# A change to a kernel

A Trainium2 kernel in raw Bass. Each change is traced through the code before it is run; then its result is given, and at the end why.

## The reference

~~~python
import numpy as np
import jax
import jax.numpy as jnp
def _softmax(x, axis=-1):
    return jax.nn.softmax(x, axis=axis)
def _gelu(x):
    return jax.nn.gelu(x, approximate=True)
def _silu(x):
    return jax.nn.silu(x)
def _sigmoid(x):
    return jax.nn.sigmoid(x)
def _layernorm(x, axis=-1, eps=1e-05):
    m = jnp.mean(x, axis=axis, keepdims=True)
    v = jnp.var(x, axis=axis, keepdims=True)
    return (x - m) / jnp.sqrt(v + eps)
def _scatter_add(tgt, idx, src, axis=0):
    return tgt.at[idx].add(src)
def _segment_sum(src, seg, n):
    return jax.ops.segment_sum(src, seg, n)
kernel_name = 'mk_adj_resnorm_d2_adj_r2_c3e8ef'
def setup_inputs(seed: int=0):
    np.random.seed(seed)
    _w = jnp.asarray
    def _rec_inputs():
        import jax
        import jax.numpy as jnp
        _gk = jax.random.key(seed)
        x = -0.000929 + 1 * jax.random.normal(jax.random.fold_in(_gk, 1), (8192, 128), jnp.float32)
        _a = jax.random.bernoulli(jax.random.fold_in(_gk, 2), 0.000244141, (8192, 8192))
        _a = jnp.logical_or(_a, jnp.swapaxes(_a, -1, -2))
        _a = jnp.logical_or(_a, jnp.eye(8192, dtype=bool))
        _af = _a.astype(jnp.float32)
        _af = _af * jax.random.uniform(jax.random.fold_in(_gk, 3), (8192, 8192), jnp.float32, 0.05, 1)
        adj = _af
        return (x, adj)
    x, adj = _rec_inputs()
    def _L0_gnn_setup():
        import jax, jax.numpy as jnp
        import numpy as np
        OVERFLOW_MARGIN = 1e-08
        N, D, OUT = (4096, 128, 128)
        key = jax.random.key(seed)
        k1, k2, k3 = jax.random.split(key, 3)
        values = jax.random.normal(k1, (N, D), dtype=jnp.float32)
        adjacency = jax.random.uniform(k2, (N, N), dtype=jnp.float32)
        W = jax.random.normal(k3, (D, OUT), dtype=jnp.float32) * 0.05
        b = jnp.zeros((OUT,), dtype=jnp.float32)
        return {'values': values, 'adjacency': adjacency, 'W': W, 'b': b}
    _L0_gnn_all = _L0_gnn_setup()
    _L0_gnn_in = {k: v for k, v in _L0_gnn_all.items() if k in ('W', 'b')}
    del _L0_gnn_all
    def _L1_gnn_setup():
        import jax, jax.numpy as jnp
        import numpy as np
        N = 8192
        C = 128
        F = 128
        key = jax.random.key(seed)
        k1, k2, k3, k4 = jax.random.split(key, 4)
        X = jax.random.normal(k1, (N, C), dtype=jnp.float32)
        adj = jax.random.uniform(k2, (N, N), dtype=jnp.float32)
        W = jax.random.normal(k3, (C, F), dtype=jnp.float32) * 0.05
        b = jax.random.normal(k4, (F,), dtype=jnp.float32) * 0.05
        return {'X': X, 'adj': adj, 'W': W, 'b': b}
    _L1_gnn_all = _L1_gnn_setup()
    _L1_gnn_in = {k: v for k, v in _L1_gnn_all.items() if k in ('W', 'b')}
    del _L1_gnn_all
    return {'x': x, 'adj': adj, 'L0_gnn_W': _L0_gnn_in['W'], 'L0_gnn_b': _L0_gnn_in['b'], 'L1_gnn_W': _L1_gnn_in['W'], 'L1_gnn_b': _L1_gnn_in['b']}
def reference(x, adj, L0_gnn_W, L0_gnn_b, L1_gnn_W, L1_gnn_b):
    import jax
    import jax.numpy as jnp
    def _L0_gnn_ref(values, adjacency, W, b):
        import jax, jax.numpy as jnp
        import numpy as np
        OVERFLOW_MARGIN = 1e-08
        N, D, OUT = (4096, 128, 128)
        fc_sc = values @ W + b
        d = jnp.sum(adjacency, axis=1)
        d_inv_sqrt = 1.0 / (jnp.sqrt(d) + OVERFLOW_MARGIN)
        laplacian = adjacency * d_inv_sqrt[:, None] * d_inv_sqrt[None, :]
        return laplacian @ fc_sc
    def _L1_gnn_ref(X, adj, W, b):
        import jax, jax.numpy as jnp
        import numpy as np
        N = 8192
        C = 128
        F = 128
        adj_hat = adj + jnp.eye(adj.shape[0], dtype=adj.dtype)
        d_inv_sqrt = 1.0 / jnp.sqrt(jnp.sum(adj_hat, axis=1))
        adj_norm = adj_hat * d_inv_sqrt[:, None] * d_inv_sqrt[None, :]
        out = adj_norm @ (X @ W) + b
        return jax.nn.relu(out)
    x = _layernorm(x + _L0_gnn_ref(x, adj, L0_gnn_W, L0_gnn_b), axis=-1)
    x = _layernorm(x + _L1_gnn_ref(x, adj, L1_gnn_W, L1_gnn_b), axis=-1)
    return x
_drawn_inputs = setup_inputs
def setup_inputs(seed=0):
    import zlib
    import numpy as np
    out = dict(_drawn_inputs(seed))
    spreads = {'L0_gnn_b': (0.0, 0.1)}
    factors = {}
    for name, (base, spread) in spreads.items():
        noise = np.random.default_rng([zlib.crc32(name.encode()), seed]).standard_normal(out[name].shape)
        drawn = base * np.exp(spread * noise) if base else spread * noise
        out[name] = jnp.asarray(drawn.astype(out[name].dtype))
    for name, factor in factors.items():
        out[name] = (out[name] * factor).astype(out[name].dtype)
    return out
~~~

## The kernel

This version passes the check below. Parts that the changes do not touch are left out, as marked.

~~~python
from contextlib import ExitStack
import concourse.bass as bass
from concourse import mybir
P = 128
N = 8192
T = 512
Q = T // P
NB = N // T
TILE = Q * T
HALF = TILE // 2
HQ = Q // 2
NEAR = [3] * NB
FAR_PARTS = 4
OWN_SLOTS = 3
H_SLOTS, LENT1_SLOTS = 4, 14
SHORT_HELD = (5, 9, 10, 11, 12, 13)
LENT3_SLOTS = 6
RING = 4
MORE = 2
AHEAD = {1: 0, 2: 0, 3: 1}
BANKS = 6
W = P + 1
SPILLED, NAT_AT = 9, 7
NAT_BYTES = 16384
PANEL_TAIL = 4
FOLDED, SCALED, NEAR_EVERY, FLUSH_LAG = 2.0, 4.0, 0.7, 0.6
SPLIT_LAG = 2
PREPARE = 4
TURN_EVERY, TURN1_LAG, FEATURES1_LAG = 2, 3, 1
ROWS3 = [r for k in range(NB // 2) for r in (NB - 1 - k, k)]
ALU = mybir.AluOpType
ACT = mybir.ActivationFunctionType
AX = mybir.AxisListType
F32 = mybir.dt.float32
F32R = mybir.dt.float32r
def held(j):
    return min(j, NEAR[j])
def early(i, j):
    return i + held(j) >= j
def far_width(i):
    return T * len([j for j in range(i, NB) if not early(i, j)])
def far_pieces(i, t):
    width, out = far_width(i), []
    for q in range(Q):
        first, last = max(q * width, t * TILE), min((q + 1) * width, (t + 1) * TILE)
        if first < last:
            out.append((q, t - q * width // TILE, first - t * TILE, last - t * TILE))
    return out
def phase(r):
    near = [(1, r, j) for j in range(r, NB) if early(r, j)]
    far = [(0, r, t) for t in range(far_width(r) // T)]
    panel = [(1, i, r - 1) for i in range(r, NB)] if r else []
    half = len(far) // 2
    row = far[:half] + near + far[half:]
    if not panel:
        return row
    kept = min(PANEL_TAIL, len(panel) - 1)
    middle = panel[:len(panel) - kept]
    spread = sorted([((k + 0.5) / len(row), 1, e) for k, e in enumerate(row)] +
                    [((k + 0.5) / len(middle) if k else 0.3 / len(row), 0, e) for k, e in enumerate(middle)])
    return [e for _, _, e in spread] + panel[len(panel) - kept:]
def up(i):
    return NB - 1 - i
class Plan:
    def __init__(self):
        self.loads, self.row_end, self.phase_start = [], [], []
        for r in range(NB):
            self.phase_start.append(len(self.loads))
            self.loads += phase(r)
            needed = [n for n, (sweep, i, j) in enumerate(self.loads) if i == r]
            self.row_end.append(max(needed))
        self.loads += [(2, i, j) for i in reversed(range(NB - 1)) for j in reversed(range(i + 1, NB))]
        self.loads += [(3, i, j) for i in ROWS3 for j in reversed(range(i + 1))]
        number = {key: n for n, key in enumerate(self.loads)}
        self.takes, self.pe_before, self.degree_at = [], {}, []
        ready = [end + SCALED for end in self.row_end]
        steps = []
        for j in range(NB):
            steps.append((self.row_end[j] + FOLDED, 0, "row", j, j))
            for k in range(held(j) + 1):
                steps.append((ready[j] + NEAR_EVERY * k, 1, "near", j - k, j))
            for i in range(j + 1, NB):
                steps.append((max(number[(1, i, j)] + 0.5, ready[j]), 2, "panel", i, j))
        needs, order = [], []
        reached = 0
        for place, _, kind, i, j in sorted(steps):
            reached = max(reached, place)
            if kind == "row":
                self.pe_before.setdefault(len(self.takes), []).extend([("features0", j), ("degree", j)])
                self.degree_at.append(len(self.takes))
                continue
            needs.append(min(-int(-reached // 1), NB * NB - 1))
            order.append(reached)
            self.takes.append((number[(1, i, j)], i, j, (0,)))
        self.natives = len(self.takes)
        for sweep, i, j in self.loads[NB * NB:]:
            n = number[(sweep, i, j)]
            needs.append(max(n, needs[-1]))
            order.append(max(n, order[-1]))
            self.takes.append((n, i, j, (0, 1) if sweep == 2 and not early(i, j) else (1,)))
        self.end = len(self.takes)
        self.needs = needs
        self.row_takes = {i: [u for u in range(self.natives) if self.takes[u][1] == i] for i in range(NB)}
        self.left_takes = {i: [u for u in self.row_takes[i] if self.takes[u][2] < i] for i in range(NB)}
        for i in range(SPILLED):
            assert max(self.takes[u][2] for u in self.row_takes[i]) < i + NAT_AT
        self.group = []
        first, self.last = {}, {}
        for u, (n, i, j, layers) in enumerate(self.takes):
            of = {}
            for layer in layers:
                if u >= self.natives:
                    kind = "late0" if layer == 0 else ("right1" if j > i else "left1")
                    g = of[layer] = (kind, i)
                    first.setdefault(g, u)
                    self.last[g] = u
            self.group.append(of)
        self.first = first
        feature_needed = {}
        for u, (_, i, j, layers) in enumerate(self.takes):
            if 1 in layers:
                feature_needed.setdefault(j, u)
        self.late_rows = [i for i in reversed(range(NB)) if ("late0", i) in first]
        self.turn0, self.turn1, self.features1 = {}, {}, {}
        before = -TURN_EVERY
        for i in reversed(range(NB)):
            end = self.last[("late0", i)] if i in self.late_rows else self.row_takes[i][-1]
            need = feature_needed[i]
            before = self.turn0[i] = min(max(end + 2, before + TURN_EVERY), need)
            self.turn1[i] = min(before + TURN1_LAG, need)
            self.features1[i] = min(self.turn1[i] + FEATURES1_LAG, need)
        self.empty = {g: u + 1 for g, u in self.last.items()}
        self.turn_out = {}
        for m, i in enumerate(ROWS3):
            g = ("left1", i)
            if m >= 2:
                self.empty[g] = max(self.empty[g], self.turn_out[ROWS3[m - 2]])
            self.turn_out[i] = self.empty[g] + 1
            if m >= 1:
                self.turn_out[i] = max(self.turn_out[i], self.turn_out[ROWS3[m - 1]] + 2)
        for table, kind in ((self.turn0, "turn0"), (self.turn1, "turn1"), (self.features1, "features1")):
            for i in reversed(range(NB)):
                if kind != "turn0" or i in self.late_rows:
                    self.pe_before.setdefault(min(table[i], self.end), []).append((kind, i))
        for i in ROWS3:
            self.pe_before.setdefault(min(self.turn_out[i], self.end), []).append(("turn_out", i))
        self.bank, self.bank_turn = {}, {}
        ends, used = [-1] * BANKS, [0] * BANKS
        for g in sorted(first, key=lambda g: first[g]):
            b = min(range(BANKS), key=lambda b: ends[b])
            assert ends[b] <= first[g], (g, ends)
            self.bank[g], self.bank_turn[g] = b, used[b]
            ends[b] = self.empty[g]
            used[b] += 1
        self.visits_before = [max(v for v in range(2 * self.natives) if v % BANKS == b) + 1 for b in range(BANKS)]
        lo_order = []
        for u, (n, i, j, layers) in enumerate(self.takes):
            key = (order[u] + (FLUSH_LAG if u < self.natives else SPLIT_LAG), 0.3)
            lo_order.append(max(key, lo_order[-1] if lo_order else key))
        self.take_of = {n: u for u, (n, _, _, _) in enumerate(self.takes)}
        last_late0 = max(self.last[g] for g in self.last if g[0] == "late0")
        self.lent_again = last_late0
        holds = [None] * (OWN_SLOTS + LENT1_SLOTS + LENT3_SLOTS)
        self.slot, self.held_before = [], []
        for n, (sweep, i, j) in enumerate(self.loads):
            usable = list(range(OWN_SLOTS))
            if sweep < 2:
                usable += range(OWN_SLOTS, OWN_SLOTS + LENT1_SLOTS)
            if sweep == 3:
                usable += range(OWN_SLOTS + LENT1_SLOTS, OWN_SLOTS + LENT1_SLOTS + LENT3_SLOTS)
            def free_at(s):
                m = holds[s]
                if m is None:
                    return -1 if s < OWN_SLOTS + LENT1_SLOTS else needs[last_late0]
                if m not in self.take_of:
                    return m
                return needs[self.take_of[m]]
            def short(s):
                return s < OWN_SLOTS or s - OWN_SLOTS in SHORT_HELD
            fit = [s for s in usable if free_at(s) < n]
            assert fit, (n, self.loads[n], [free_at(s) for s in usable])
            lasting = sweep == 1 and j >= i
            s = min(fit, key=lambda s: (lasting and short(s), free_at(s), s))
            self.slot.append(s)
            self.held_before.append(holds[s])
            holds[s] = n
        def last_on(slots):
            return max([u for u in range(self.natives) if self.slot[self.takes[u][0]] - OWN_SLOTS in slots])
        self.feature_clear = {}
        for i in range(NB):
            over = [H_SLOTS + (o - NAT_BYTES) // (TILE * 4) for o in (i * T * 4, NB * T * 4 + i * T * 4) if o >= NAT_BYTES]
            self.feature_clear[i] = 2 * last_on(over) + 2 if over else 0
        first_use = {0: 2 * last_on(range(LENT1_SLOTS - 4, LENT1_SLOTS)) + 1, 2: 2 * last_on([0]) + 1,
                     3: 2 * last_late0 + 1}
        self.buffer, self.half_before, where = [], [], {}
        for u, (n, _, _, _) in enumerate(self.takes):
            sweep = self.loads[n][0]
            ring = [(0, b) for b in range(RING)] + ([(sweep, b) for b in range(MORE)] if sweep == 3 or u <= last_late0 else [])
            for half in range(2):
                if u < self.natives:
                    self.buffer.append(None)
                    self.half_before.append(None)
                    continue
                b = min(ring, key=lambda b: where.get(b, first_use[b[0]]))
                self.buffer.append(b)
                self.half_before.append(where.get(b, first_use[b[0]]))
                where[b] = 2 * u + half
        self.landings, seen = [], [0] * len(holds)
        self.summed, self.far_summed, total, far_total = [], [], 0, 0
        for n, (sweep, i, j) in enumerate(self.loads):
            seen[self.slot[n]] += 1
            self.landings.append(seen[self.slot[n]])
            first_of_more = sweep == 1 and j == i < NB - 1
            total += sweep == 1 and j >= i and not first_of_more
            far_total += sweep == 0
            self.summed.append(total + first_of_more)
            self.far_summed.append(far_total)
        inf = float("inf")
        def ahead(k, sub):
            return k + AHEAD[self.loads[self.takes[k][0]][0]] if sub and k < self.end else k
        def hi_key(k, sub):
            k = ahead(k, sub)
            return (order[k], 0.25, k, sub) if k < self.end else (inf, 0, k, sub)
        def lo_key(k, sub):
            k = ahead(k, sub)
            return (*lo_order[k], k, sub) if k < self.end else (inf, 0, k, sub)
        act, dve, pool = [], [], []
        for u in range(self.natives):
            dve.append((lo_key(u, 0), "flush", u))
        for u in range(self.natives, self.end):
            act.append((hi_key(u, 0), "high", u))
            dve.append((lo_key(u, 0), "low", u))
        for n in range(NB * NB):
            sweep, i, j = self.loads[n]
            if sweep == 0:
                act.append(((n, 0, 0, 0), "far", n))
            elif j >= i:
                dve.append(((n, 0, 0, 0), "sum", n))
        self.splits = [j for j in reversed(range(NB)) if any(not early(i, j) for i in range(j))]
        for j in self.splits:
            at = number[(2, max(i for i in range(j) if not early(i, j)), NB - 1)] - 2
            act.append(((at, 0.2, 0, 0), "split_high", j))
            dve.append(((at + SPLIT_LAG, 0.31, 0, 0), "split_low", j))
        for i in range(NB):
            row = self.row_end[i]
            dve.append(((row + 0.6, 0, 0, 0), "fold", i))
            dve.append(((row + FOLDED + 0.1, 0, 0, 0), "take_degree", i))
            pool.append(((self.degree_at[i], 0, 0), "root", i))
            dve.append(((row + SCALED - 0.8, 0, 0, 0), "make_scale", i))
            dve.append(((row + SCALED - 0.8, 1, 0, 0), "features0", i))
            if i < SPILLED:
                pool.append(((self.row_takes[i][-1] + 1, 1, 0), "store_nat", i))
        for g in self.last:
            k = self.empty[g]
            (act if g[0] in ("late0", "right1") else dve).append(
                ((hi_key if g[0] in ("late0", "right1") else lo_key)(k, 1), "empty_" + g[0], g[1]))
            if g[0] == "right1":
                pool.append(((k, 2, 0), "store_right1", g[1]))
        for i in reversed(range(NB)):
            k0, k1, k2 = self.turn0[i], self.turn1[i], self.features1[i]
            split = min(k0 + 1, k1)
            if i in self.late_rows:
                dve.append((lo_key(max(k0 - PREPARE, self.turn0[i + 1] + 1), 2), "prepare", i))
            dve.append((lo_key(k0, 3), "add_x", i))
            pool.append(((split, 4, 0), "rstd_x1", i))
            dve.append((lo_key(split, 5), "make_x1", i))
            act.append((hi_key(k1, 6), "x1_columns", i))
            act.append((hi_key(k2, 7), "features1_high", i))
            dve.append((lo_key(k2, 8), "features1_low", i))
            pool.append(((split, 5, 0), "store_x1", i))
            free = self.turn0[i + 2] if i + 2 < NB else self.degree_at[NB - 1]
            pool.append(((max(k0 - 5, free), 9, up(i)), "load_x", i))
        for m, i in enumerate(ROWS3):
            k = self.turn_out[i]
            dve.append((lo_key(k, 3), "add_x1", i))
            pool.append(((k + 1, 4, 0), "rstd_out", i))
            dve.append((lo_key(k + 1, 5), "make_shift", i))
            act.append((hi_key(k + 2, 5), "make_out", i))
            pool.append(((k + 2, 5, 0), "store_out", i))
            free = self.turn_out[ROWS3[m - 2]] if m >= 2 else self.features1[0]
            pool.append(((max(self.empty[("left1", i)] - 6, free), 9, m), "load_x1", i))
        self.act = [e[1:] for e in sorted(act)]
        self.dve = [e[1:] for e in sorted(dve)]
        self.pool = [e[1:] for e in sorted(pool)]
    def nth(self, engine, kinds):
        return {(kind, i): m for m, (kind, i) in enumerate(e for e in engine if e[0] in kinds)}
def gnn_kernel(
    nc: bass.Bass,
    x_rows: bass.AP,
    x_cols: bass.AP,
    adj_tiles: bass.AP,
    adj_far: bass.AP,
    w0: bass.AP,
    b0: bass.AP,
    w1: bass.AP,
    b1: bass.AP,
    out: bass.AP,
    x1_rows: bass.AP,
    sums_rows: bass.AP,
    nat_rows: bass.AP,
):
    plan = Plan()
    loads, takes, end = plan.loads, plan.takes, plan.end
    SLOTS = OWN_SLOTS + LENT1_SLOTS + LENT3_SLOTS
    with ExitStack() as ctx:
        def sem(name):
            return ctx.enter_context(nc.semaphore(name))
        top = [-(-nc.sbuf_base // 64) * 64]
        def at(offset, name, shape, dtype=F32):
            return nc.alloc_sbuf_tensor_at(name, shape, dtype, offset=offset)
        def take_bytes(nbytes):
            offset = top[0]
            top[0] += -(-nbytes // 64) * 64
            return offset
        def put(name, shape, dtype=F32):
            nbytes = 4
            for d in shape[1:]:
                nbytes *= d
            return at(take_bytes(nbytes), name, shape, dtype)
        feats, feats_w = NB * Q * P * 4, NB * Q * W * 4
        feat0_at, high0_at, feat1_at = take_bytes(feats_w), take_bytes(feats), take_bytes(2 * feats)
        feat0 = at(feat0_at, "feat0", [P, NB * Q, W])
        feat0_low = at(feat0_at, "feat0_low", [P, NB * Q, W], F32R)
        feat_low = [feat0_low[:, :, :P], at(feat1_at, "feat1_low", [P, NB * Q, P], F32R)[:, :, :]]
        feat_high = [at(high0_at, "feat0_high", [P, NB * Q, P], F32R)[:, :, :],
                     at(feat1_at + feats, "feat1_high", [P, NB * Q, P], F32R)[:, :, :]]
        nat_last = at(feat1_at, "nat_last", [P, (NB - SPILLED) * Q, W])
        ring_at = take_bytes(2 * RING * HALF * 4)
        high_ring = {0: at(ring_at, "high0", [P, RING, HALF], F32R)}
        low_ring = {0: at(ring_at + RING * HALF * 4, "low0", [P, RING, HALF], F32R)}
        own = put("own", [P, OWN_SLOTS, TILE])
        lent1_h = at(high0_at, "lent1_h", [P, H_SLOTS, TILE])
        lent1 = at(feat1_at + NAT_BYTES, "lent1", [P, LENT1_SLOTS - H_SLOTS, TILE])
        lent3 = at(feat0_at, "lent3", [P, LENT3_SLOTS, TILE])
        offset = feat0_at + LENT3_SLOTS * TILE * 4
        high_ring[2] = at(high0_at, "high2", [P, MORE, HALF], F32R)
        low_ring[2] = at(feat0_at, "low2", [P, MORE, HALF], F32R)
        high_ring[3] = at(offset, "high3", [P, MORE, HALF], F32R)
        low_ring[3] = at(offset + MORE * HALF * 4, "low3", [P, MORE, HALF], F32R)
        stage_at_byte = take_bytes(2 * T * 4)
        stage = at(stage_at_byte, "stage", [P, 2, T])
        o = at(stage_at_byte, "o", [P, 2, Q, P])
        scratch = take_bytes(8 * T * 4 + 64)
        run = at(scratch, "run", [P, TILE])
        rowsum = at(scratch + 16 * T, "rowsum", [P, T])
        x_t = at(scratch + 20 * T, "x_t", [P, 2, T])
# ... lines 347 to 376 left out
        def raw(n):
            s = plan.slot[n]
            if s < OWN_SLOTS:
                return own[:, s, :]
            s -= OWN_SLOTS
            if s < LENT1_SLOTS:
                return lent1_h[:, s, :] if s < H_SLOTS else lent1[:, s - H_SLOTS, :]
            return lent3[:, s - LENT1_SLOTS, :]
        def nat(i):
            if i < SPILLED:
                return feat0[:, (i + NAT_AT) * Q:(i + NAT_AT + 1) * Q, :]
            return nat_last[:, (i - SPILLED) * Q:(i - SPILLED + 1) * Q, :]
        def high(m):
            ring, b = plan.buffer[m]
            return high_ring[ring][:, b, :]
        def low(m):
            ring, b = plan.buffer[m]
            return low_ring[ring][:, b, :]
        acc = [ctx.enter_context(nc.psum_tensor(f"acc{b}", [P, T], F32)) for b in range(BANKS)]
        turned = ctx.enter_context(nc.psum_tensor("turned", [P, T], F32))
        mixed = ctx.enter_context(nc.psum_tensor("mixed", [P, T], F32))
# ... lines 398 to 449 left out
        stage_at = plan.nth(plan.act, ("empty_right1",))
        late = {i: m for m, i in enumerate(plan.late_rows)}
        third = {i: m for m, i in enumerate(ROWS3)}
        def ring_of_x(i):
            r = up(i) % 2
            loaded = sum(16 * (2 if k < SPILLED else 1) for k in range(i, NB) if up(k) % 2 == r)
            return r, loaded
        def ring_of_x1(i):
            r = third[i] % 2
            before = ring_of_x(0 if up(0) % 2 == r else 1)[1]
            loaded = sum(16 * (2 if k != NB - 1 else 1) for k in ROWS3[:third[i] + 1] if third[k] % 2 == r)
            return r, before + loaded
        block = ctx.enter_context(nc.Block())
        @block.sync
        def _(sp):
            sp.dma_start(w_sb[:, :], w0).then_inc(const_landed, 16)
            sp.dma_start(b_sb[:, :], b0.partition_broadcast(P)).then_inc(const_landed, 16)
            for n, (sweep, i, j) in enumerate(loads):
                if n in plan.phase_start:
                    k = plan.phase_start.index(n)
# ... lines 470 to 472 left out
                m = plan.held_before[n]
                if m is not None:
                    if loads[m][0] == 0:
                        sp.wait_ge(far_summed, plan.far_summed[m])
# ... lines 477 to 480 left out
                    else:
                        sp.wait_ge(low_ready, 2 * (plan.take_of[m] - plan.natives) + 2)
                elif plan.slot[n] >= OWN_SLOTS + LENT1_SLOTS:
                    sp.wait_ge(halves_used, 2 * plan.lent_again + 2)
                source = adj_far[plan.far_summed[n] - 1] if sweep == 0 else adj_tiles[i, j]
                sp.dma_start(raw(n), source).then_inc(tile_landed[plan.slot[n]], 16)
        @block.gpsimd
# ... lines 488 to 497 left out
            def stored(i):
                m = stage_at[("empty_right1", i)]
                pool.wait_ge(sums_stored[m % 2], 16 * (m // 2 + 1))
# ... lines 501 to 552 left out
        def _(pe):
            for u in range(end + 1):
# ... lines 555 to 607 left out
                if u == end:
                    break
                n, i, j, layers = takes[u]
                if u < plan.natives:
                    pe.wait_ge(feat0_ready, j + 1)
                    pe.wait_ge(tile_landed[plan.slot[n]], 16 * plan.landings[n])
# ... lines 614 to 624 left out
                    continue
                for layer in layers:
                    g = plan.group[u][layer]
                    if u == plan.first[g]:
# ... lines 629 to 632 left out
                    if layer == 0:
                        pe.wait_ge(split_ready, plan.splits.index(j) + 1)
                    else:
                        pe.wait_ge(feat1_ready, up(j) + 1)
                for half in range(2):
                    a_high, a_low = high(2 * u + half), low(2 * u + half)
                    pe.wait_ge(low_ready, 2 * (u - plan.natives) + half + 1)
                    if half == 1 and u == plan.last.get(("left1", i)):
                        bank = acc[plan.bank[("left1", i)]]
                        for q in range(Q):
                            for f in (feat_high[1], feat_low[1]):
                                nc.tensor.matmul(bank[:, q * P:(q + 1) * P], f[:, i * Q + q, :], ident_r[:, :],
                                                 start=False, stop=False,
                                                 skip_group_check=True)
                    for layer in layers:
                        g = plan.group[u][layer]
                        for c in range(HQ):
# ... lines 650 to 652 left out
                            bank = acc[plan.bank[g]][:, :]
                            nc.tensor.matmul(bank, f_high, a_high[:, chunk], start=(u == plan.first[g] and q == 0), stop=False)
                            nc.tensor.matmul(bank, f_high, a_low[:, chunk], start=False, stop=False)
                            mm = nc.tensor.matmul(bank, f_low, a_high[:, chunk], start=False,
                                                  stop=(u == plan.last[g] and q == Q - 1))
                    mm.then_inc(halves_used, 1)
        @block.scalar
        def _(act):
            for kind, i in plan.act:
                if kind == "high":
                    n = takes[i][0]
                    act.wait_ge(tile_landed[plan.slot[n]], 16 * plan.landings[n])
                    if i == plan.natives:
                        act.wait_ge(tile_summed, plan.summed[-1])
                        act.wait_ge(far_summed, plan.far_summed[-1])
                    for half in range(2):
                        m = 2 * i + half
                        act.wait_ge(halves_used, plan.half_before[m] + 1)
                        nc.scalar.copy(high(m), raw(n)[:, half * HALF:(half + 1) * HALF])\
                            .then_inc(high_ready, 1)
                elif kind == "far":
# ... lines 674 to 680 left out
                    ins.then_inc(far_summed, 1)
                elif kind == "split_high":
                    if i == plan.splits[0]:
                        act.wait_ge(halves_used, 2 * plan.natives)
                        act.wait_ge(tile_summed, plan.summed[-1])
                        act.wait_ge(far_summed, plan.far_summed[-1])
# ... lines 687 to 708 left out
                elif kind == "make_out":
# ... lines 710 to 713 left out
                    else:
                        for r in range(2):
                            act.wait_ge(sums_stored[r], 16 * len([k for k in stage_at.values() if k % 2 == r]))
                    for q in range(Q):
                        ins = nc.scalar.activation(o[:, m % 2, q, :], h[:, q, :], ACT.Identity, bias=shift[:, q:q + 1],
# ... lines 719 to 732 left out
        def _(dve):
            taken = [0]
            def then(ins):
                taken[0] += 1
                ins.then_inc(dve_step, 1)
                dve.wait_ge(dve_step, taken[0])
# ... lines 739 to 743 left out
            def moments_of_h():
                for q in range(Q):
                    ins = nc.vector.bn_stats(stats[:, q, :], h[:, q, :])
                then(ins)
                for q in range(Q):
                    ins = nc.vector.bn_aggr(moments[:, q, :], stats[:, q, :])
                then(ins)
                nc.vector.tensor_scalar(var[:, :], moments[:, :, 1], 1e-5, None, ALU.add).then_inc(var_ready, 1)
            def normalise(m, dst, done):
                dve.wait_ge(rstd_ready, m + 1)
                for q in range(Q):
                    ins = nc.vector.tensor_scalar(dst[:, q, :], h[:, q, :], moments[:, q, 0:1], rstd[:, q:q + 1],
                                                  ALU.subtract, ALU.mult)
                ins.then_inc(done, 1)
            held_back = []
            for kind, i in plan.dve:
                if kind == "low":
                    n = takes[i][0]
                    for half in range(2):
                        m = 2 * i + half
                        dve.wait_ge(high_ready, m - 2 * plan.natives + 1)
                        nc.vector.tensor_tensor(low(m), raw(n)[:, half * HALF:(half + 1) * HALF],
                                                high(m).bitcast(F32), ALU.subtract).then_inc(low_ready, 1)
                elif kind == "sum":
                    held_back.append(i)
                    if len(held_back) == 2:
                        if loads[i][1] > 0:
                            dve.wait_ge(row_folded, loads[i][1])
                        for n in held_back:
                            dve.wait_ge(tile_landed[plan.slot[n]], 16 * plan.landings[n])
                        nc.vector.tensor_tensor(run[:, :], raw(held_back[0]), raw(i), ALU.add).then_inc(tile_summed, 1)
                    elif len(held_back) > 2:
                        dve.wait_ge(tile_landed[plan.slot[i]], 16 * plan.landings[i])
                        dve.wait_ge(tile_summed, plan.summed[i] - 1)
                        nc.vector.tensor_tensor(run[:, :], run[:, :], raw(i), ALU.add).then_inc(tile_summed, 1)
                elif kind == "fold":
                    n = held_back[-1]
                    whole = run[:, :]
                    if len(held_back) == 1:
                        dve.wait_ge(tile_landed[plan.slot[n]], 16 * plan.landings[n])
                        dve.wait_ge(row_folded, i)
# ... lines 785 to 787 left out
                    then(nc.vector.tensor_tensor(run[:, :HALF], whole[:, :HALF], whole[:, HALF:], ALU.add))
                    if len(held_back) == 1:
                        dve.sem_inc(tile_summed, 1)
                    held_back.clear()
# ... lines 792 to 794 left out
                elif kind == "flush":
                    _, r, j, _ = takes[i]
                    before = [u for u in plan.row_takes[r] if u < i]
                    for half in range(2):
# ... lines 799 to 831 left out
                elif kind == "features0":
# ... lines 833 to 835 left out
                    nc.vector.memset(feat0[:, i * Q:(i + 1) * Q, P:W], 1.0)
                    for q in range(Q):
                        ins = nc.vector.tensor_scalar(feat0[:, i * Q + q, :P], biased[:, q, :],
                                                      scale[:, i, 0, q:q + 1], None, ALU.mult)
                    ins.then_inc(feat0_ready, 1)
                elif kind == "split_low":
                    k = plan.splits.index(i)
                    dve.wait_ge(split_high_ready, k + 1)
                    rows = slice(i * Q, (i + 1) * Q)
                    nc.vector.tensor_tensor(feat_low[0][:, rows, :], feat0[:, rows, :P],
                                            feat_high[0][:, rows, :].bitcast(F32), ALU.subtract).then_inc(split_ready, 1)
                elif kind == "prepare":
                    r, loaded = ring_of_x(i)
                    dve.wait_ge(x_landed[r], loaded)
                    if i >= SPILLED:
                        dve.wait_ge(visit_flushed, 2 * plan.row_takes[i][-1] + 2)
                    early_sums = nat_in[:, r] if i < SPILLED else nat(i)
                    for q in range(Q):
                        ins = nc.vector.scalar_tensor_tensor(
                            out=x_in[:, r, q, :], in0=early_sums[:, q, :P], scalar=scale[:, i, 0, q:q + 1],
                            in1=x_in[:, r, q, :], op0=ALU.mult, op1=ALU.add)
                    ins.then_inc(prepared, 1)
                elif kind == "add_x":
                    r, loaded = ring_of_x(i)
                    if i in late:
                        dve.wait_ge(turn0_done, late[i] + 1)
                        dve.wait_ge(prepared, late[i] + 1)
                    else:
                        dve.wait_ge(x_landed[r], loaded)
                        dve.wait_ge(visit_flushed, 2 * plan.row_takes[i][-1] + 2)
                    if i < NB - 1:
                        dve.wait_ge(x1_ready, up(i))
                    for q in range(Q):
                        ins = nc.vector.scalar_tensor_tensor(
                            out=h[:, q, :], in0=turned_q[:, q, :] if i in late else nat(i)[:, q, :P],
                            scalar=scale[:, i, 0, q:q + 1], in1=x_in[:, r, q, :], op0=ALU.mult, op1=ALU.add)
                    ins.then_inc(h_ready, 1)
                    dve.wait_ge(h_ready, up(i) + 1)
                    moments_of_h()
                elif kind == "make_x1":
                    if i < NB - 1:
                        dve.wait_ge(turn1_done, up(i))
                        dve.wait_ge(x1_stored, 16 * up(i))
                    normalise(norm[(kind, i)], x1, x1_ready)
                elif kind == "features1_low":
                    dve.wait_ge(feat1_high_ready, up(i) + 1)
                    for q in range(Q):
                        ins = nc.vector.scalar_tensor_tensor(
                            out=feat_low[1][:, i * Q + q, :], in0=mixed_q[:, q, :], scalar=scale[:, i, 1, q:q + 1],
                            in1=feat_high[1][:, i * Q + q, :].bitcast(F32), op0=ALU.mult, op1=ALU.subtract)
                    ins.then_inc(feat1_ready, 1)
                elif kind == "empty_left1":
                    g = ("left1", i)
                    b, m, (r, loaded) = plan.bank[g], third[i], ring_of_x1(i)
                    dve.wait_ge(halves_used, 2 * plan.last[g] + 2)
                    if m >= 2:
                        dve.wait_ge(turn_out_done, m - 1)
                    if i == NB - 1:
                        ins = nc.vector.tensor_copy(y_t[:, r, :], acc[b][:, :])
                    else:
                        dve.wait_ge(x_landed[r], loaded)
                        ins = nc.vector.tensor_tensor(y_t[:, r, :], acc[b][:, :], sums_in[:, r, :], ALU.add)
                    ins.then_inc(bank_emptied[b], 1)
                    dve.wait_ge(bank_emptied[b], plan.bank_turn[g] + 1)
                    dve.sem_inc(y_t_ready, 1)
                elif kind == "add_x1":
                    m, (r, loaded) = third[i], ring_of_x1(i)
                    dve.wait_ge(turn_out_done, m + 1)
                    if m == 0:
                        dve.wait_ge(x1_stored, 16 * NB)
                        dve.wait_ge(x1_ready, NB)
                    else:
                        dve.wait_ge(out_ready, m)
                    for q in range(Q):
                        ins = nc.vector.scalar_tensor_tensor(
                            out=z[:, q, :], in0=turned_q[:, q, :], scalar=scale[:, i, 1, q:q + 1],
                            in1=b_sb[:, :], op0=ALU.mult, op1=ALU.add)
                    ins.then_inc(z_ready, 1)
                    dve.wait_ge(z_ready, 2 * m + 1)
                    dve.wait_ge(x_landed[r], loaded)
                    nc.vector.scalar_tensor_tensor(out=h[:, :, :], in0=z[:, :, :], scalar=0.0,
                                                   in1=x_in[:, r], op0=ALU.max, op1=ALU.add).then_inc(z_ready, 1)
                    dve.wait_ge(z_ready, 2 * m + 2)
                    moments_of_h()
                elif kind == "make_shift":
                    dve.wait_ge(rstd_ready, norm[(kind, i)] + 1)
                    if third[i] >= 1:
                        dve.wait_ge(out_ready, third[i])
                    nc.vector.scalar_tensor_tensor(out=shift[:, :], in0=moments[:, :, 0], scalar=-1.0, in1=rstd[:, :],
                                                   op0=ALU.mult, op1=ALU.mult).then_inc(shift_ready, 1)
def kernel(x, adj, L0_gnn_W, L0_gnn_b, L1_gnn_W, L1_gnn_b):
    import numpy as _np
    import concourse.bacc as _bacc
    from concourse.bass_utils import run_bass_kernel_spmd as _run
    arrays = {
        "x_rows": _np.ascontiguousarray(_np.asarray(x).reshape(NB, Q, P, P).transpose(0, 2, 1, 3)),
        "x_cols": _np.ascontiguousarray(_np.asarray(x).T),
        "adj_tiles": _np.ascontiguousarray(
            _np.asarray(adj).reshape(NB, T, NB, Q, P).transpose(0, 2, 4, 3, 1)).reshape(NB, NB, P, TILE),
        "adj_far": _np.concatenate([
            _np.asarray(adj)[i * T:(i + 1) * T, N - far_width(i):].reshape(Q, P, far_width(i)).transpose(1, 0, 2)
            .reshape(P, -1, TILE).transpose(1, 0, 2) for i in range(NB) if far_width(i)]),
        "w0": _np.ascontiguousarray(L0_gnn_W),
        "b0": _np.ascontiguousarray(L0_gnn_b),
        "w1": _np.ascontiguousarray(L1_gnn_W),
        "b1": _np.ascontiguousarray(L1_gnn_b),
    }
    nc = _bacc.Bacc("TRN2", target_bir_lowering=False, num_devices=1, dynamic_dma_scratch_size=8192)
    args = [nc.dram_tensor(name, a.shape, F32, kind="ExternalInput").ap() for name, a in arrays.items()]
    args.append(nc.dram_tensor("out_rows", (NB, P, Q, P), F32, kind="ExternalOutput").ap())
    args.append(nc.dram_tensor("x1_rows", (NB, P, Q, P), F32, kind="Internal").ap())
    args.append(nc.dram_tensor("sums_rows", (NB, P, T), F32, kind="Internal").ap())
    args.append(nc.dram_tensor("nat_rows", (SPILLED, P, Q, W), F32, kind="Internal").ap())
    gnn_kernel(nc, *args)
    r = _run(nc, [arrays], core_ids=[0])
    got = r.results[0]["out_rows"]
    return _np.ascontiguousarray(got.transpose(0, 2, 1, 3)).reshape(N, P)
~~~

## The check

Each version is built for the chip and then run in the instruction-level simulator with its race detector on. The run must end, and the outputs must be finite and agree with the reference within bounds. A version can fail by a data race, a semaphore race, a deadlock, NaN or inf, wrong values, a read of memory that it has not written, or a refusal by the build. The simulator fills memory that was never written with NaN and refuses most reads of bytes that still belong to an earlier tile.

## Change 1, to the kernel above

~~~diff
--- before.py
+++ after.py
@@ -9,7 +9,7 @@
 TILE = Q * T
 HALF = TILE // 2
 HQ = Q // 2
-NEAR = [3] * NB
+NEAR = [3] * 12 + [2, 2, 2, 6]
 FAR_PARTS = 4
 OWN_SLOTS = 3
 H_SLOTS, LENT1_SLOTS = 4, 14
@@ -17,15 +17,17 @@
 LENT3_SLOTS = 6
 RING = 4
 MORE = 2
-AHEAD = {1: 0, 2: 0, 3: 1}
+AHEAD = {1: 0, 2: 1, 3: 1}
 BANKS = 6
 W = P + 1
 SPILLED, NAT_AT = 9, 7
 NAT_BYTES = 16384
-PANEL_TAIL = 4
-FOLDED, SCALED, NEAR_EVERY, FLUSH_LAG = 2.0, 4.0, 0.7, 0.6
+PANEL_TAIL = 3
+FOLDED, SCALED, NEAR_EVERY, FLUSH_LAG = 2.0, 4.0, 1.2, 0.6
 SPLIT_LAG = 2
+SPLIT_EARLY = 3
 PREPARE = 4
+LASTING = 15
 TURN_EVERY, TURN1_LAG, FEATURES1_LAG = 2, 3, 1
 ROWS3 = [r for k in range(NB // 2) for r in (NB - 1 - k, k)]
 ALU = mybir.AluOpType
@@ -37,8 +39,10 @@
     return min(j, NEAR[j])
 def early(i, j):
     return i + held(j) >= j
+def far_columns(i):
+    return [j for j in range(i, NB) if not early(i, j)]
 def far_width(i):
-    return T * len([j for j in range(i, NB) if not early(i, j)])
+    return T * len(far_columns(i))
 def far_pieces(i, t):
     width, out = far_width(i), []
     for q in range(Q):
@@ -179,7 +183,7 @@
                 return s < OWN_SLOTS or s - OWN_SLOTS in SHORT_HELD
             fit = [s for s in usable if free_at(s) < n]
             assert fit, (n, self.loads[n], [free_at(s) for s in usable])
-            lasting = sweep == 1 and j >= i
+            lasting = sweep == 1 and j >= i and j >= LASTING
             s = min(fit, key=lambda s: (lasting and short(s), free_at(s), s))
             self.slot.append(s)
             self.held_before.append(holds[s])
@@ -228,19 +232,22 @@
         for u in range(self.natives):
             dve.append((lo_key(u, 0), "flush", u))
         for u in range(self.natives, self.end):
-            act.append((hi_key(u, 0), "high", u))
-            dve.append((lo_key(u, 0), "low", u))
+            act.append((hi_key(u, 0) + (0,), "high", u))
+            dve.append((lo_key(u, 0) + (0,), "low", u))
         for n in range(NB * NB):
             sweep, i, j = self.loads[n]
             if sweep == 0:
                 act.append(((n, 0, 0, 0), "far", n))
             elif j >= i:
                 dve.append(((n, 0, 0, 0), "sum", n))
-        self.splits = [j for j in reversed(range(NB)) if any(not early(i, j) for i in range(j))]
-        for j in self.splits:
-            at = number[(2, max(i for i in range(j) if not early(i, j)), NB - 1)] - 2
-            act.append(((at, 0.2, 0, 0), "split_high", j))
-            dve.append(((at + SPLIT_LAG, 0.31, 0, 0), "split_low", j))
+        split_at = {}
+        for u, (n, i, j, layers) in enumerate(self.takes):
+            if u >= self.natives and 0 in layers:
+                split_at.setdefault(j, max(u - SPLIT_EARLY, self.natives))
+        self.splits = sorted(split_at, key=lambda j: split_at[j])
+        for m, j in enumerate(self.splits):
+            act.append((hi_key(split_at[j], 0) + (m + 1,), "split_high", j))
+            dve.append((lo_key(split_at[j], 0) + (m + 1,), "split_low", j))
         for i in range(NB):
             row = self.row_end[i]
             dve.append(((row + 0.6, 0, 0, 0), "fold", i))
@@ -933,8 +940,9 @@
         "adj_tiles": _np.ascontiguousarray(
             _np.asarray(adj).reshape(NB, T, NB, Q, P).transpose(0, 2, 4, 3, 1)).reshape(NB, NB, P, TILE),
         "adj_far": _np.concatenate([
-            _np.asarray(adj)[i * T:(i + 1) * T, N - far_width(i):].reshape(Q, P, far_width(i)).transpose(1, 0, 2)
-            .reshape(P, -1, TILE).transpose(1, 0, 2) for i in range(NB) if far_width(i)]),
+            _np.concatenate([_np.asarray(adj)[i * T:(i + 1) * T, j * T:(j + 1) * T] for j in far_columns(i)], axis=1)
+            .reshape(Q, P, far_width(i)).transpose(1, 0, 2).reshape(P, -1, TILE).transpose(1, 0, 2)
+            for i in range(NB) if far_width(i)]),
         "w0": _np.ascontiguousarray(L0_gnn_W),
         "b0": _np.ascontiguousarray(L0_gnn_b),
         "w1": _np.ascontiguousarray(L1_gnn_W),
~~~

### Trace

1. Hunks in order.
- `NEAR` becomes 3 for columns 0..11, 2 for 12..14 and 6 for 15. It feeds `held`, `early`, the near and far loads, the native takes, the splits and the late layer-0 takes.
- `AHEAD[2]` goes from 0 to 1, so sub-events of sweep 2 on ACT and DVE move one take later.
- `PANEL_TAIL` 3 and `NEAR_EVERY` 1.2 alter load and take order.
- `SPLIT_EARLY` and `LASTING` are new constants.
- `far_columns` lists columns, and `far_width` counts them.
- `lasting` narrows the slot preference.
- "high" and "low" keys gain a fifth element. Splits are keyed by take, and `splits` is reordered.
- The host gathers `adj_far` column by column.

2. Far sets. With t(j) = j - held(j), the values are 0 for j ≤ 3, 1..8 for j = 4..11, then 10, 11, 12 and 9.
- Row 0 has far columns 4..15 (12). Row 7 has 11..15 (5). Row 8 has 12..15 (4).
- Row 9 has 12, 13, 14, row 10 has 13, 14, row 11 has 14, and row 12 has none.
- The widths equal those of `NEAR = 3`, so the part counts are unchanged. Width 11T with q=1 spans tiles 2..5, which is four parts, the value of `FAR_PARTS`.
- Row 9's set is no longer a suffix, because column 15 is near there. Would a slice `N - far_width(i):` count 15 twice and lose 12? The new host code concatenates `for j in far_columns(i)`, so the device sums the right columns. Order inside the row sum is immaterial.

3. Coverage of products. Sweep 2 uses layers `(0, 1)` only when `not early(i, j)`, and native near takes run over `k in range(held(j) + 1)`. For column 15 these are rows 15..9, exactly the early rows. Each (i, j) enters layer 0 once.

4. Native sums storage. Is the `SPILLED` assertion met? Row 8's highest native column is 11, below 15. Rows with column 15 start at 9, which is `SPILLED`, so they live in `nat_last`. That needs 7·4·129·4 = 14448 bytes, under `NAT_BYTES`. `nat(8)` lies on feature 15's rows. Row 8's last near take sits near row_end[11]+7.6, well before features of row 15.

5. End of the native part, by hand.
- Phase 12 loads 236..243 (row_end 240). Phase 13 loads 244..249 (row_end 247).
- Phase 14 loads (14,13) 250, (14,14) 251, (14,15) 252, (15,13) 253. Phase 15 loads 254 and 255.
- Column 14 is ready at 256, and its takes are at 256, 257.2, 258.4. Column 15 is ready at 259, and its seven takes end at 266.2.
- Does "degree" 15 at 257 precede its left takes? (15,14) is taken at 256 and its flush key is 256.6, before `take_degree` at 257.1.
- `needs` is capped at 255, so own slots fit from load 256 on, and natives need no load above 255.

6. Slot assertion `assert fit`. Held near tiles at row 12 number 3+2+1+4 = 10, and at row 13 they number 3+2+5 = 10, which is the old steady count. At load 250 the residents are five of column 15, two of column 14, three of column 13 and (15,12), so 11 of 17. Slower near takes add a few in early phases. The full table is not run, so a small doubt stays. `lasting` changes only the `min` key, never membership of `fit`.

7. Features of layer 1 now begin during natives. (15,15) is take natives-7, so `turn0[15]` = natives-5, `turn1` = natives-2 and `features1` = natives-1. Could ACT write feature 15 over a raw tile still in use?
- Offsets 30720 and 63488 give raw lent slots 5 and 9, and `feature_clear[15]` = 2·last_on+2 is recomputed from the new slots.
- The wait that uses it is in left-out lines. It can need at most 2·natives halves.
- PE can deliver these without feature 15, since its first `feat1_ready` wait is at take natives. DVE's `features1_low` comes after flush natives-1. No cycle forms.
- The low half at 30720 misses `nat_last`, which ends at 14448.
- Row 14 has `turn0` natives-3. `make_x1(15)` has key natives-4 before it, and `add_x` waits `x1_ready` ≥ 1, so `h` is not overwritten early.

8. Sweep-2 ring buffers. `low2` lies on feat0 bytes 0..8191, and features 0..3 take 8256 bytes. Columns 0..3 have t = 0 and are never split. `high2` covers `feat0_high` for j = 0..3, also unsplit. `first_use[2]` is the last native take out of lent slot 0. Slots rotate by earliest free, so that lies far after column 3's panels of phase 4.

9. Split order. First layer-0 uses are (11,14) at natives+7, then 13 and 12. Column 15 comes at natives+21 in row 8, then 11 and below follow. `splits` = 14, 13, 12, 15, 11, ... is sorted by position, and PE waits `plan.splits.index(j) + 1`, which matches.
- `split_high(14)` follows high(natives+4). It waits `halves_used` ≥ 2·natives, `tile_summed` and `far_summed` at `i == plan.splits[0]`. Being first on ACT, it protects all later splits, which overwrite `lent1_h`.
- `split_low` waits `split_high_ready`, so feat0 is rewritten only after native PE reads.
- Key tuples of mixed length compare safely. A fourth element 0 is below any sub, and k differs otherwise.

10. `AHEAD[2] = 1` as a deadlock question. A bank group ending at take L empties on ACT after high(L+2).
- PE may need that bank at L+1, since `ends[b] <= first[g]` permits it. high(L+2), second half, is m = 2L+5.
- With six buffers it needs half 2L-1, and with four it needs 2L+1, the last half of take L. Neither needs L+1.
- Its load reuses one of three own slots, freed by low(L-1).
- For `features1` clipped to need u, ACT runs high(u+1) first, needing at most take u-1. DVE's low(u+1) needs only that high.
- Pool keys are unshifted. `load_x`, at (turn0[i+2], 9) or later, waits for an `add_x` that in sweep 2 is behind low(turn0+1), which needs take turn0-1 at most. The rstd for features used there has an earlier pool key. No cycle appears.

11. PSUM turns. Row 11's late0 ends at natives+7, its turn is at +9 and its need at +14. Row 10 turns at +14 and row 9 at +20, each two or more takes after its group's end. The shifted empty after high(L+2) needs no later PE work, so turn0 at L+2 is served.

12. Weighing. The host gather matches the device's far list, and the counts agree with `summed` and `far_summed`. The riskiest new access is the high half of feature 15 of layer 1 written before the natives end, over raw slot 9. The recomputed `feature_clear` closes it, though its wait is unprinted. Next are the reordered splits, closed by the `plan.splits[0]` waits. Residual risks are a cycle through unseen lines or the slot assertion. The forecast is a pass.

Verdict before the run: it passes the check (chance of passing: 86 in 100).

### Result

The version passed the check. It also gave the right result on a Trainium2 chip.

## Why change 1 passed

A near version gave wrong values:

~~~text
output 0 (8192, 128): relative error 2.270e-02 (under 2e-2 is asked for); farthest at (4621, 125): 2.1351699829101562 for 1.1551707983016968
~~~

From that version to this one:

~~~diff
--- before.py
+++ after.py
@@ -18,5 +18,5 @@
 RING = 4
 MORE = 2
-AHEAD = {1: 0, 2: 0, 3: 1}
+AHEAD = {1: 0, 2: 1, 3: 1}
 BANKS = 6
 W = P + 1
@@ -40,6 +40,8 @@
 def early(i, j):
     return i + held(j) >= j
+def far_columns(i):
+    return [j for j in range(i, NB) if not early(i, j)]
 def far_width(i):
-    return T * len([j for j in range(i, NB) if not early(i, j)])
+    return T * len(far_columns(i))
 def far_pieces(i, t):
     width, out = far_width(i), []
@@ -939,6 +941,7 @@
             _np.asarray(adj).reshape(NB, T, NB, Q, P).transpose(0, 2, 4, 3, 1)).reshape(NB, NB, P, TILE),
         "adj_far": _np.concatenate([
-            _np.asarray(adj)[i * T:(i + 1) * T, N - far_width(i):].reshape(Q, P, far_width(i)).transpose(1, 0, 2)
-            .reshape(P, -1, TILE).transpose(1, 0, 2) for i in range(NB) if far_width(i)]),
+            _np.concatenate([_np.asarray(adj)[i * T:(i + 1) * T, j * T:(j + 1) * T] for j in far_columns(i)], axis=1)
+            .reshape(Q, P, far_width(i)).transpose(1, 0, 2).reshape(P, -1, TILE).transpose(1, 0, 2)
+            for i in range(NB) if far_width(i)]),
         "w0": _np.ascontiguousarray(L0_gnn_W),
         "b0": _np.ascontiguousarray(L0_gnn_b),
~~~

The rule that decides the case comes from the code. For row block i, the row sums from `adj_far` plus those from the near tiles must cover each column block from i on once. With `NEAR` ending in `[2, 2, 2, 6]`, column 15 is near from row block 9 on, while columns 12, 13 and 14 are far for block 9, 13 and 14 for block 10, and 14 for block 11. Those sets do not end at the last column. The host line `for j in far_columns(i)` gathers exactly the columns that `early` excludes, so the degrees stay right.

The near version kept `N - far_width(i):`. For block 9 that slice starts at 8192 - 1536 = 6656 and takes columns 13, 14 and 15: 12 is lost and 15 is summed twice. Block 10 gets 14 and 15, and block 11 gets 15. The widths are the same, so shapes, counts and semaphores agree and only values go wrong. The message's farthest element is at row 4621, which lies in block 9 (4608 to 5119). A wrong degree there scales that row and its features.

The `AHEAD` hunk also differs, but it only reorders instructions. No run separates it from the others. Under the old `NEAR = [3] * NB` every far set was a suffix, which protected the slice there.

The trace in hindsight. The forecast was right. Step 2 decided it: it listed block 9's far columns as 12, 13, 14, asked whether the old slice would "count 15 twice and lose 12", and closed that with `for j in far_columns(i)`. It did not say that blocks 10 and 11 also stop being suffixes. The recounted loads 236 to 255, the take positions, slots 5 and 9 and the 14448 bytes hold. The pass settles the slot assertion left open in step 6, and for the simulated run the cycles doubted in steps 7 and 10. Step 7 rested on a left-out wait for `feature_clear`, and step 10 on left-out PE and Pool lines.

To carry over. When a per-column table replaces a uniform one, check for each row block whether code that slices a range by its width still selects the same set of columns; equal widths hide the difference.
